# A change to a kernel

A Trainium2 kernel in raw Bass. Each change is traced through the code before it is run; then its result is given, and at the end why.

## The inputs

The reference program's inputs, by name, type and shape:

~~~text
L0_attn_x: float32 [4, 1024, 128]
L0_attn_Wq: float32 [128, 128]
L0_attn_bq: float32 [128]
L0_attn_Wk: float32 [128, 128]
L0_attn_bk: float32 [128]
L0_attn_Wv: float32 [128, 128]
L0_attn_bv: float32 [128]
L0_attn_Wo: float32 [128, 128]
L0_attn_bo: float32 [128]
L0_attn_J_attn: float32 [16, 8, 8]
L0_attn_lambda_attn: float32 []
L0_ffn_centroids: float32 [8, 128]
L0_ffn_gamma: float32 [8, 128]
L0_ffn_beta: float32 [8, 128]
L0_ffn_W1: float32 [8, 512, 128]
L0_ffn_b1: float32 [8, 512]
L0_ffn_W2: float32 [8, 128, 512]
L0_ffn_b2: float32 [8, 128]
L0_c: float32 [4, 128]
L0_wmod: float32 [128, 768]
~~~

## The kernel

This version passes the check below. Parts that the changes do not touch are left out, as marked.

~~~python
import concourse.bass as bass
from concourse import mybir
from contextlib import ExitStack
F32 = mybir.dt.float32
BF16 = mybir.dt.bfloat16
I32 = mybir.dt.int32
ALU = mybir.AluOpType
ACT = mybir.ActivationFunctionType
AX = mybir.AxisListType
B, S, D = 4, 1024, 128
H, HD = 16, 8
E, FF = 8, 512
P = 128
TB = S // P
NT = B * TB
HG = 4
NG = H // HG
GROUPS = B * NG
HALF = 512
EPS = 1e-5
BIG = 1e30
FC = FF // P
BODY_ROWS = (B - 1) * S
PHASES = ((0, (BODY_ROWS + E * (P - 1)) // P, BODY_ROWS + P, 0),
          ((BODY_ROWS + E * (P - 1)) // P, (S + E * (P - 1)) // P, S + P, E * (BODY_ROWS + P)))
SPLIT = PHASES[0][1]
SLOT_TILES = SPLIT + PHASES[1][1]
assert (SPLIT, SLOT_TILES) == (31, 46)
ROW = 2 * HD
TERMS = 6
KROWS = ROW * TERMS
MROWS = KROWS + 3
# ... lines 33 to 36 left out
def build(nc, x, Wq, bq, Wk, bk, Wv, bv, Wo, bo, J, lam, cent, gamma, beta, W1, b1, W2, b2, c, wmod, out):
    ctx = ExitStack()
    with ctx:
        def sb(name, shape, dt=F32):
            return ctx.enter_context(nc.sbuf_tensor(name, shape, dt))
        def sem(name):
            return ctx.enter_context(nc.semaphore(name))
        def dram(name, shape, dt=F32):
            return nc.dram_tensor(name, shape, dt, kind="Internal").ap()
        q_parts = dram("q_parts", [B, H, 3, ROW, S], BF16)
        k_parts = dram("k_parts", [B, H, 3, ROW, S], BF16)
# ... lines 48 to 51 left out
        X = sb("X", [P, NT, D])
        ident = sb("ident", [P, P])
        identb = sb("identb", [P, P], BF16)
# ... lines 55 to 63 stand in the diff
        bv_b = sb("bv_b", [P, D])
        bo_b = sb("bo_b", [P, D])
        silu = sb("silu", [P, 4, B])
        modT = sb("modT", [P, 2, B])
        MB = sb("MB", [P, B, 4, D])
        ga_bo = sb("ga_bo", [P, B, D])
        stat = sb("stat", [P, NT, 6])
        lnt = sb("lnt", [P, 8, NT])
# ... lines 72 to 79 left out
        OT = sb("OT", [P, 2, HALF])
# ... lines 81 to 83 left out
        arenaB = sb("arenaB", [P, 12544])
        Aap = arenaA[:, :]
        Bap = arenaB[:, :]
        stacks = Aap[:, 0:16384].bitcast(BF16).rearrange("p (r s h q) -> p r s h q", r=4, s=2, h=HG)
        SQ = lambda r, h: stacks[:, r, 0, h, :]
# ... lines 89 to 95 stand in the diff
        FB = 8192
        xs_halves = [Aap[:, at:at + U * ROWW] for at in (8192, 16384)]
# ... lines 98 to 104 left out
        YS = Aap[:, 13824:14848].rearrange("p (r d) -> p r d", r=U)
        W1C = [Aap[:, at:at + FF] for at in (FB, 14848, 15360)]
        T32 = Bap[:, 0:5120].rearrange("p (k s) -> p k s", k=5)
        T16 = Bap[:, 5120:11264].bitcast(BF16).rearrange("p (k j s) -> p k j s", k=4, j=3)
        VA = Bap[:, 11264:11264 + TB * H * VW].rearrange("p (g t h w) -> p g t h w", g=NG, t=TB, h=HG)
        wraw = Bap[:, 9216:9728].rearrange("p (n d) -> p n d", n=4)
        silu_b = Bap[:, 9728:10240].rearrange("p (b d) -> p b d", b=B)
        wm = Bap[:, 10240:11008]
        XN = T32[:, 3, :].rearrange("p (t d) -> p t d", d=D)
        NUM, DEN, AT, H2f = (T32[:, k, :] for k in range(4))
        H2 = H2f.rearrange("p (t d) -> p t d", d=D)
        PAY = Bap[:, 5120:5120 + TB * ROWW].rearrange("p (t w) -> p t w", w=ROWW)
        PAYI = Bap[:, 5120:5120 + TB * ROWW].bitcast(I32).rearrange("p (t w) -> p t w", w=ROWW)
        WOG = sb("WOG", [P, B, D])
        triu = sb("triu", [P, P], BF16)
        onesb = sb("onesb", [P, P], BF16)
        after = sb("after", [P, P], BF16)
        iotai = sb("iotai", [P, 96], I32)
        iota_f = sb("iota_f", [P, 96])
        iota_e, iota_t, iota_n = iota_f[:, 0:E], iota_f[:, 0:SLOT_TILES], iota_f[:, 48:48 + NT + 1]
# ... lines 125 to 129 left out
        base = sb("base", [P, E])
# ... lines 131 to 134 left out
        b1p = sb("b1p", [P, E * FC])
# ... lines 136 to 140 left out
        ts = Bap[:, 1100:1100 + 5 * SPLIT].rearrange("p (k t) -> p k t", k=5)
        PS = ctx.enter_context(nc.psum_tensor("PS", [P, 8, HALF], F32))
# ... lines 143 to 159 stand in the diff
        xs_in = [sem(f"xs_in{k}") for k in range(NX)]
        y_out = [sem(f"y_out{k}") for k in range(U)]
# ... lines 162 to 167 left out
        SB_, EB, MB_ = 3, 4, 2
        CHUNKS = [((0,), 4), ((0, 1, 2, 3), 0), ((1,), 4), ((0, 1), 2), ((2,), 4), ((0, 1), 3), ((3,), 4), ((2, 3), 2),
# ... lines 170 to 172 left out
        NM = len(CHUNKS)
# ... lines 174 to 177 left out
        chunk_cols = lambda k: len(CHUNKS[k][0]) * (CHUNKS[k][1] + 1) * P
        SEQ = [("m", 1, k) for k in range(EARLY, NM)] + [("m", 2, 0), ("m", 2, 1), ("T", 1, 0)] + \
# ... lines 180 to 186 stand in the diff
        LEAD = -1400
        NEWTON = 3
        MOMENTS = 6 + 3 * NEWTON
        root = lambda name, n0, at, n1=MOMENTS: tuple((at + (n - n0) // 2, "D", (name, n)) for n in range(n0, n1))
        ATT = 6
        POST_AT = {0: ((24, "D", "denominators"),),
# ... lines 193 to 196 left out
                      root("root_h", 0, ATT + 22, 6) + ((ATT + 25, "R", "S"),),
                   3: tuple(it for n in range(6) for it in ((n, "D", ("best", n)), (n, "D", ("root_h", 6 + n)))) +
# ... lines 199 to 205 stand in the diff
        def item_cost(g, n, kind, k, prep):
            dve, pe_ = (D_COST.get(k, 110), 0) if kind == "D" else R_COST[k] if kind == "R" else P_COST[PREP[k][0]] if kind == "P" else \
# ... lines 208 to 211 left out
        def schedule(prep, post, last):
            groups, n = [], 0
# ... lines 214 to 220 stand in the diff
                cost = [item_cost(g, m, kind, k, prep) for m, (kind, _, k) in enumerate(seq)]
                pace = (sum(SLOT_COST) + sum(c[1] for c in cost)) / max(1, sum(c[0] for c in cost))
                slots, clock, m = [], 0, 0
                for i in range(NU * HG):
                    clock += SLOT_COST[i]
                    while m < len(seq) and (sum(c[0] for c in cost[:m]) * pace <= clock + LEAD or i == NU * HG - 1):
                        clock += cost[m][1]
                        slots.append(i)
                        m += 1
                items = []
                for m, (kind, ahead, k) in enumerate(seq):
                    items.append((n, slots[m], kind, (g + ahead) % NG, ahead, k))
# ... lines 233 to 239 stand in the diff
        N_END = N1 + (B - 2) * PER + BODIES["last"][1]
# ... lines 241 to 257 left out
        TAIL_BANKS = ((0, None), (1, None), (0, 0), (1, 1), (0, 2), (0, 4))
# ... lines 259 to 281 left out
        TENSORS = ((0, q_parts, 0), (2, k_parts, HD), (1, k_parts, 0), (3, q_parts, HD))
        PARTS_OUT = 12 * 16
# ... lines 284 to 305 stand in the diff
                sp.wait_ge(max_used, index + 1 + MB_)
# ... lines 307 to 309 left out
            def store_half(b, g, half):
                sp.wait_ge(ot_ok, (b * NG + g) * 2 + half + 2)
                sp.dma_start(o_raw[bass.ds(b, 1), g, :, half * HALF:(half + 1) * HALF].rearrange("a p q -> (a p) q"),
                             OT[:, half, :]).then_inc(ot_out[half], 16)
            def prepared(b):
                sp.wait_ge(stored, b + 1)
                sp.sem_inc(sp_turn, 1)
# ... lines 317 to 337 stand in the diff
            def load_denominators(b):
                for half in range(2):
                    sp.wait_ge(ot_out[half], ((b + 1) * NG + 1) * 16)
                sp.dma_start(DENP[:, :], by_head(b)[:, HD, :].rearrange("k (t q) -> k t q", t=TB)).then_inc(den_in, 16)
            def store_reciprocals(b):
                sp.wait_ge(den_ok, b + 1)
                sp.dma_start(r_den[bass.ds(b, 1), :, :].rearrange("a h (t q) -> (a h t) q", t=TB), DENP[:, :]).then_inc(rden_out, 16)
# ... lines 345 to 427 left out
        def _(pool):
# ... lines 429 to 431 left out
            g.memset(mask[:, :], 0.0)
# ... lines 433 to 439 stand in the diff
            g.iota(token[:, :], [[P, NT]], base=0, channel_multiplier=1)
            g.memset(pad_row[:, 0:3 * D], 0.0)
            g.iota(pad_row[:, 3 * D:3 * D + 1].bitcast(I32), [[0, 1]], base=B * S, channel_multiplier=1).then_inc(pool_chain, 1)
# ... lines 443 to 448 stand in the diff
                            pattern=[[1, P]], channel_multiplier=-1)
# ... lines 450 to 499 stand in the diff
                xb = X[:, bass.ds(b * TB, TB), :]
                g.tensor_tensor(xb, xb, ga_bo[:, bass.ds(b, 1), :].to_broadcast([P, TB, D]), ALU.add).then_inc(res_ok, 1)
            def split_batch(b):
                for n, (k, dst, off) in enumerate(TENSORS):
                    split(b, n, split_ok)
                    pool.wait_ge(split_ok, b * 4 + n - 3)
# ... lines 506 to 538 left out
            def send_rows(b):
# ... lines 540 to 542 left out
                pool.wait_ge(sorted_out, (b + 1) * TB * 16)
# ... lines 544 to 549 stand in the diff
                split_batch(b)
# ... lines 551 to 553 left out
            for n in TILES:
                pool.wait_ge(ys_ok, n + 1)
# ... lines 556 to 565 left out
        @block.scalar
# ... lines 567 to 584 stand in the diff
            for half in range(2):
                act.sem_inc(ot_out[half], 16)
            def tanh_q(b):
                act.wait_ge(q32_ok, b + 1)
                if not (isinstance(b, int) and b == 0):
                    act.wait_ge(stored, b)
# ... lines 591 to 608 left out
            def act_steps(body):
# ... lines 610 to 614 left out
                if body != "first":
                    g = BEST_IN[body]
                    steps[g, min(NU - 1, unit_of(body, g, "D", ("best", 0)))] = [(3, sigmoid, -1)]
# ... lines 618 to 628 stand in the diff
            def evacuate(b, g, half):
                act.wait_ge(pv_ok, (b * NG + g) * NU + max(u for u in HALF_END if HALF_END[u] == half) + 1 + EB)
                act.wait_ge(ot_out[half], (b * NG + g + 1) * 16)
                a.activation(OT[:, half, :], PS[:, 7, :], ACT.Copy).then_inc(ot_ok, 1)
            def attention(b, body):
                steps = act_steps(body)
# ... lines 635 to 694 left out
        def _(pe):
            t_ = nc.tensor
# ... lines 697 to 717 stand in the diff
                if what == "X":
# ... lines 719 to 726 left out
                elif what == "V":
                    for t in range(4):
                        n = half * 4 + t
                        last = mm(PS[:, bank, t * P:(t + 1) * P], HT[:, n * P:(n + 1) * P], wT[:, 2, :], start=(t == 0),
# ... lines 731 to 736 stand in the diff
            def after_attention(b, step, bank):
                half = int(step[1]) if len(step) > 1 else 0
                if step[0] == "O":
                    if half == 0:
                        pe.wait_ge(at_ok, b + 1)
                    for t in range(4):
                        n = half * 4 + t
                        last = mm(PS[:, bank, t * P:(t + 1) * P], AT[:, n * P:(n + 1) * P],
                                  WOG[:, bass.ds(b, 1), :].rearrange("p a d -> p (a d)"), start=(t == 0), stop=True,
                                  skip_group_check=True)
                elif step[0] == "H":
                    if half == 0:
                        pe.wait_ge(h2_ok, b + 1)
                    for t in range(4):
                        last = t_.transpose(PS[:, bank, t * P:(t + 1) * P], H2[:, half * 4 + t, :], ident[:, :])
# ... lines 752 to 758 stand in the diff
                    mm(PS[:, bank, 0:TB * E], triu[:, :], ohb[:, :], start=True, stop=True, skip_group_check=True)
                    for k in range(1, TB):
                        mm(PS[:, bank, k * E:TB * E], onesb[:, :], ohb[:, 0:(TB - k) * E], start=False, stop=True,
                           skip_group_check=True)
# ... lines 763 to 765 left out
            def maximum(kind, g, k, free, bank, loads, group):
# ... lines 767 to 793 left out
                last.then_inc(max_ps, 1)
            def turn_weights(k):
# ... lines 796 to 812 stand in the diff
                qc, kb = UNITS[u]
                pe.wait_ge(exp_ok, ((b * NG + g) * NU + u + 1) * HG + SB_)
                if kb == 0:
                    pe.wait_ge(ot_ok, (b * NG + g) * 2 + qc + 1)
                off = max(0, kb - 4 * qc) * P
                for h in range(HG):
                    last = mm(PS[32 * h:32 * h + VW, 7, off:HALF],
# ... lines 820 to 827 stand in the diff
                    gi = b * NG + g
                    todo = BODIES[body][0][g]
                    for u, (qc, kb) in enumerate(UNITS):
# ... lines 831 to 837 stand in the diff
                            pe.wait_ge(exp_ok, gi * NU * HG + n + 1)
                            bank = PS[:, 4 + n % SB_, :]
                            last = mm(bank[:, off:HALF], SK(g, h)[0:MROWS, kb * P:(kb + 1) * P],
                                      SQ(g, h)[0:MROWS, qc * HALF + off:(qc + 1) * HALF], start=True, stop=True, skip_group_check=True)
                            if u in DIAG:
                                last = mm(bank[:, off:off + P], identb[:, :], after[:, :], start=False, stop=True,
                                          skip_group_check=True)
# ... lines 845 to 912 left out
        def _(dve):
            v = nc.vector
            count = [0]
            def link(ins):
                count[0] += 1
                ins.then_inc(dve_chain, 1)
                dve.wait_ge(dve_chain, count[0])
            def tt(o, a, b_, op):
                return v.tensor_tensor(o, a, b_, op)
            def moment_step(n, L, st):
                if n == 0:
                    tt(L(0), st[:, :, 1], st[:, :, 4], ALU.add)
                    tt(L(2), st[:, :, 2], st[:, :, 5], ALU.add)
                    return tt(L(1), st[:, :, 1], st[:, :, 4], ALU.subtract)
                if n == 1:
                    v.tensor_scalar(L(0), L(0), 0.5, None, ALU.mult)
                    return tt(L(3), L(1), L(1), ALU.mult)
                if n == 2:
                    return v.scalar_tensor_tensor(L(4), L(3), D / 4.0, L(2), ALU.mult, ALU.add)
                if n == 3:
                    return v.tensor_scalar(L(5), L(4), 1.0 / D, EPS, ALU.mult, ALU.add)
                if n == 4:
                    return v.tensor_scalar(L(6).bitcast(I32), L(5).bitcast(I32), 1, None, ALU.logical_shift_right)
                if n == 5:
                    return v.tensor_scalar(L(7).bitcast(I32), L(6).bitcast(I32), -1.0, float(0x5f3759df), ALU.mult, ALU.add)
                if n % 3 == 0:
                    return v.scalar_tensor_tensor(L(6), L(7), -0.5, L(7), ALU.mult, ALU.mult)
                if n % 3 == 1:
                    return tt(L(6), L(6), L(5), ALU.mult)
                return v.scalar_tensor_tensor(L(7), L(6), 1.5, L(7), ALU.add, ALU.mult)
            def normed(o, src, n):
                return v.tensor_scalar(o, src[:, bass.ds(n, 1), :].rearrange("p a d -> p (a d)"), lnt[:, 0, bass.ds(n, 1)],
# ... lines 945 to 983 stand in the diff
                    link(v.tensor_scalar(sign, gate, 0.0, 2.0, ALU.is_ge, ALU.mult))
                    v.scalar_tensor_tensor(size, gate, -1.0, gate, ALU.mult, ALU.max)
                    link(v.tensor_scalar(sign, sign, 1.0, None, ALU.subtract))
                    link(v.scalar_tensor_tensor(gate, size, 0.25, sign, ALU.max, ALU.mult))
                tt(WOG[:, :, :], MB[:, :, 0, :], wT[:, 3:4, :].to_broadcast([P, B, D]), ALU.mult)
                tt(ga_bo[:, :, :], MB[:, :, 0, :], bo_b[:, :].unsqueeze(1).to_broadcast([P, B, D]), ALU.mult).then_inc(mod_ok, 1)
                dve.wait_ge(mod_ok, 1)
# ... lines 991 to 998 left out
            def projected(b, step, bank):
                src = PS[:, bank, :]
                what, half = step[0], int(step[1])
                part = slice(half * HALF, (half + 1) * HALF)
                later = not isinstance(b, int) or b > 0
                if what == "X":
                    v.tensor_scalar(HT[:, part], src, modT[:, 1, bass.ds(b, 1)], modT[:, 0, bass.ds(b, 1)], ALU.mult, ALU.add)\
                        .then_inc(max_used, 1)
# ... lines 1007 to 1013 stand in the diff
                    if later and half == 0:
                        for g in range(NG):
                            dve.wait_ge(stack_in[g], b * 10 * 16)
# ... lines 1017 to 1047 left out
            def only_dve(b, step):
# ... lines 1049 to 1077 left out
                elif step[0] in ("root_x", "root_h"):
                    n = (AT_ROOT_X if step[0] == "root_x" else AT_ROOT_H) + step[1]
                    linked(b, n)
# ... lines 1081 to 1086 stand in the diff
                    dve.wait_ge(slots_ok, b + 1)
                    v.tensor_copy(pad_slot[:, :], base[:, :]).then_inc(pads_ok, 1)
# ... lines 1089 to 1175 left out
            def maximum(kind, place, k, index, bank, group):
# ... lines 1177 to 1213 left out
                if k == NM - 1:
# ... lines 1215 to 1225 left out
                        dve.wait_ge(m_split, group * 3 + step + 1)
# ... lines 1227 to 1249 stand in the diff
                        maximum(kind, place, k, use(body, b, i), BANKS[body][i][0] if kind != "D" else None,
                                b + 1 if kind == "P" else b - 1 if kind in "RD" else b * NG + g + ahead)
# ... lines 1252 to 1319 left out
~~~

## The check

Each version is built for the chip and then run in the instruction-level simulator with its race detector on. The run must end, and the outputs must be finite and agree with the reference within bounds. A version can fail by a data race, a semaphore race, a deadlock, NaN or inf, wrong values, a read of memory that it has not written, or a refusal by the build. The simulator fills memory that was never written with NaN and refuses most reads of bytes that still belong to an earlier tile.

## Change 1, to the kernel above

~~~diff
--- before.py
+++ after.py
@@ -55,9 +55,12 @@
         zero = sb("zero", [P, 1])
         mask = sb("mask", [P, S], BF16)
         wT = sb("wT", [P, 4, D])
-        rows = sb("rows", [64, D])
-        cols = sb("cols", [P, 64])
-        JB = sb("JB", [P, P])
+        rows = sb("rows", [22, D])
+        cols = sb("cols", [P, 22])
+        gamma_c, cent_c, c_c, bq_c, bk_c = (cols[:, a:b] for a, b in ((0, 8), (8, 16), (16, 20), (20, 21), (21, 22)))
+        b1c = sb("b1c", [P, E, FC])
+        Jr = sb("Jr", [P, HD])
+        of_head = sb("of_head", [P, H])
         JL = sb("JL", [P, P])
         lam_c = sb("lam_c", [P, 1])
         bqs = sb("bqs", [P, 1])
@@ -89,7 +92,7 @@
         SK = lambda r, h: stacks[:, r, 1, h, :]
         PT = Aap[:, 16384:24576].rearrange("p (r h q) -> p r h q", r=4, h=HG)
         W1r = Aap[:, 16384:20480].rearrange("p (k d) -> p k d", d=D)
-        W2r = Aap[:, 20480:24576].rearrange("p (k d) -> p k d", d=D)
+        W2r = Aap[:, 20480:24576].rearrange("p (e q c) -> p e c q", e=E, c=FC)
         WTs = Aap[:, 8192:16384]
         W1T = Aap[:, 0:4096]
         W2T = Aap[:, 4096:8192]
@@ -143,17 +146,17 @@
         ps2 = lambda k: PS[:, k:k + 2, :].rearrange("p a b -> p (a b)")
         (w_in, rows_in, bias_in, j_in, consts_ok, pool_chain, dve_chain, post_chain, cols_ps, cols_ok,
          silu_e, silu_ok, mod_ps, mod_ok, modT_ok, wT_ps, wT_ok, xn_ok, ht_ok, q32_ok, tanh_ok, k32_ok,
-         j32_ok, first_ok, split_step, split_ok, split0_q, split0_step, split0_ok, parts0_out, pool_turn,
+         j32_ok, first_ok, split_step, split_ok, split0_step, split0_ok, pool_turn,
          parts_out, stored, va_ok, max_ps, max_used, dve_turn, m_split, m_parts_ok, m_in, s_ps, exp_ok,
          pv_ok, ot_ok, res_ok, bn_ok, den_in, den_ok, rden_out, num_in, at_ok, h2_ok, h2t_ok, best_ok,
          alpha_t, alpha_ok, pay_ok, oh_ok, slots_ok, pool_step, sorted_out, sent, pads_ok, w1_in, w2_in, w_tr, w_ev, w_out, beta_in, b1_step, b1_ok, w_back,
-         tiles_ok, xsT_ps, xt_ok, w1_ok, h_ps, hr_ok, y_ps, ys_step, ys_ok, sp_turn, pads_out, ones_ok, route_chain, row_max, bias_ok) = [sem(n) for n in (
+         tiles_ok, xsT_ps, xt_ok, w1_ok, h_ps, hr_ok, y_ps, ys_step, ys_ok, sp_turn, pads_out, ones_ok, route_chain, row_max, bias_ok, silu3_ok, mb_ok, r1_ok, mid_ok, parts0_q, parts0_k, b1_in, first_ones) = [sem(n) for n in (
             "w_in rows_in bias_in j_in consts_ok pool_chain dve_chain post_chain cols_ps cols_ok silu_e silu_ok "
             "mod_ps mod_ok modT_ok wT_ps wT_ok xn_ok ht_ok q32_ok tanh_ok k32_ok j32_ok first_ok split_step "
-            "split_ok split0_q split0_step split0_ok parts0_out pool_turn parts_out stored va_ok max_ps "
+            "split_ok split0_step split0_ok pool_turn parts_out stored va_ok max_ps "
             "max_used dve_turn m_split m_parts_ok m_in s_ps exp_ok pv_ok ot_ok res_ok bn_ok den_in den_ok "
             "rden_out num_in at_ok h2_ok h2t_ok best_ok alpha_t alpha_ok pay_ok oh_ok slots_ok pool_step sorted_out sent "
-            "pads_ok w1_in w2_in w_tr w_ev w_out beta_in b1_step b1_ok w_back tiles_ok xsT_ps xt_ok w1_ok h_ps hr_ok y_ps ys_step ys_ok sp_turn pads_out ones_ok route_chain row_max bias_ok").split()]
+            "pads_ok w1_in w2_in w_tr w_ev w_out beta_in b1_step b1_ok w_back tiles_ok xsT_ps xt_ok w1_ok h_ps hr_ok y_ps ys_step ys_ok sp_turn pads_out ones_ok route_chain row_max bias_ok silu3_ok mb_ok r1_ok mid_ok parts0_q parts0_k b1_in first_ones").split()]
         stack_in = [sem(f"stack_in{g}") for g in range(NG)]
         x_in = [sem(f"x_in{b}") for b in range(B)]
         ot_out = [sem(f"ot_out{k}") for k in range(2)]
@@ -180,7 +183,7 @@
               [("m", 2, k) for k in range(2, EARLY)]
         PREP = ("X0", "X1", "Q0", "Q1", "K0", "K1", "V0", "V1", "J0", "J1")
         PREP_AT = tuple(9 + 2 * k for k in range(len(PREP)))
-        FIRST = [("P", 0, k) for k in range(len(PREP))] + [("m", 0, k) for k in range(NM)] + \
+        FIRST = [("P", 0, PREP.index(step)) for step in ("X0", "X1", "Q0", "Q1", "K0", "K1", "J0", "J1", "V0", "V1")] + [("m", 0, k) for k in range(NM)] + \
                 [("m", 1, 0), ("m", 1, 1), ("T", 0, 0)] + [("m", 1, k) for k in range(2, EARLY)]
         SLOT_COST = [70 * (kb >= 4 * qc) + (HALF - max(0, kb - 4 * qc) * P) * 0.87 for qc, kb in UNITS for h in range(HG)]
         POST = ("O0", "O1", "H0", "H1", "S", "C")
@@ -199,7 +202,8 @@
                       root("root_h", 12, 6) + ((8, "D", "norm_h0"), (8, "D", "weigh"), (9, "R", "C"), (10, "D", "norm_h1")) +
                       tuple((11 + n, "D", ("place", n)) for n in range(3))}
         POST_LAST = {0: ((18, "D", "denominators"),), 1: POST_AT[2], 2: POST_AT[3] + ((15, "D", "pads"),), 3: ((0, "D", "table"),)}
-        D_COST = dict(denominators=870, attended=1090, stats_x0=800, stats_x1=800, norm_x0=800, norm_x1=800, scale_h=1090,
+        STATS_AT = {g: ((4, "D", ("stats_b", b_)),) + tuple((5 + n // 2, "D", ("root_b", b_, n)) for n in range(MOMENTS)) for g, b_ in ((1, 2), (2, 3))}
+        D_COST = {("stats_b", b_): 1600 for b_ in (2, 3)} | dict(denominators=870, attended=1090, stats_x0=800, stats_x1=800, norm_x0=800, norm_x1=800, scale_h=1090,
                       shift_h=1090, stats_h0=800, stats_h1=800, norm_h0=800, norm_h1=800, weigh=80)
         R_COST = dict(O0=(580, 872), O1=(580, 872), H0=(580, 548), H1=(580, 548), S=(130, 640), C=(300, 500))
         P_COST = dict(X=(580, 548), Q=(580, 858), K=(580, 858), V=(770, 872), J=(580, 858))
@@ -214,7 +218,7 @@
             for g in range(NG):
                 seq = list(SEQ)
                 extra = [(at, "P", k) for k, at in enumerate(PREP_AT)] if g == 0 and prep else []
-                extra += (POST_LAST if last else POST_AT).get(g, ()) if post else ()
+                extra += post.get(g, ())
                 for at, kind, k in reversed(sorted(extra, key=lambda it: it[0])):
                     seq.insert(min(len(seq), at * len(SEQ) // STEPS), (kind, 0, k))
                 seq = [it for it in seq if not last or g + it[1] < NG]
@@ -233,7 +237,7 @@
                     n += kind != "D"
                 groups.append(items)
             return groups, n
-        BODIES = dict(first=schedule(True, False, False), middle=schedule(True, True, False), last=schedule(False, True, True))
+        BODIES = dict(first=schedule(True, STATS_AT, False), middle=schedule(True, POST_AT, False), last=schedule(False, POST_LAST, True))
         N0 = len(FIRST)
         PER = BODIES["middle"][1]
         N1 = N0 + BODIES["first"][1]
@@ -284,22 +288,32 @@
         @block.sync
         def _(sp):
             sp.dma_start(X[:, 0:TB, :], x[0].rearrange("(t p) d -> p t d", p=P)).then_inc(x_in[0], 16)
-            sp.dma_start(wm[:, :], wmod).then_inc(w_in, 16)
             for n, w in enumerate((Wq, Wk, Wv, Wo)):
                 sp.dma_start(wraw[:, n, :], w).then_inc(w_in, 16)
+            sp.dma_start(wm[:, :], wmod).then_inc(w_in, 16)
+            sp.dma_start(Jr[:, :], J.rearrange("h r c -> (h r) c")).then_inc(j_in, 16)
             for b in range(1, B):
                 sp.dma_start(X[:, b * TB:(b + 1) * TB, :], x[b].rearrange("(t p) d -> p t d", p=P)).then_inc(x_in[b], 16)
-            sp.wait_ge(pool_chain, 1)
-            for h in range(H):
-                sp.dma_start(JB[h * HD:(h + 1) * HD, h * HD:(h + 1) * HD], J[h]).then_inc(j_in, 16)
+            def ones(r):
+                sp.dma_start(stacks[KROWS:MROWS, r, 1, :, :], onesb[0:(MROWS - KROWS) * 32, :]).then_inc(ones_ok, 16)
+            sp.wait_ge(consts_ok, 1)
+            ones(0)
+            ones(1)
+            sp.dma_start(W1r.rearrange("p (e c) d -> p e (c d)", e=E), W1.rearrange("e (p c) d -> p e (c d)", c=FC)).then_inc(w1_in, 16)
+            sp.dma_start(Aap[:, 20480:24576].rearrange("p (e f) -> p e f", e=E), W2.rearrange("e d n -> d e n")).then_inc(w2_in, 16)
             Q_ROWS = ((0, 0, 3), (3, 0, 2), (5, 0, 1))
             K_ROWS = ((0, 0, 1), (1, 0, 1), (2, 0, 1), (3, 1, 1), (4, 1, 1), (5, 2, 1))
+            def load_side(b, g, side):
+                src, terms = ((q_parts, Q_ROWS), (k_parts, K_ROWS))[side]
+                for t, j, n in terms:
+                    sp.dma_start(stacks[t * ROW:(t + n) * ROW, g, side, :, :],
+                                 src[bass.ds(b, 1), g * HG:(g + 1) * HG, j:j + n, :, :].rearrange("a h j r q -> (a j r) h q"))\
+                        .then_inc(stack_in[g], 16)
             def load_group(b, g):
-                for side, src, terms in ((0, q_parts, Q_ROWS), (1, k_parts, K_ROWS)):
-                    for t, j, n in terms:
-                        sp.dma_start(stacks[t * ROW:(t + n) * ROW, g, side, :, :],
-                                     src[bass.ds(b, 1), g * HG:(g + 1) * HG, j:j + n, :, :].rearrange("a h j r q -> (a j r) h q"))\
-                            .then_inc(stack_in[g], 16)
+                load_side(b, g, 0)
+                load_side(b, g, 1)
+                load_values(g)
+            def load_values(g):
                 sp.dma_start(Vs[:, g, :], VA[:, g, :, :, :].rearrange("p t h w -> p (t h w)"))\
                     .then_inc(stack_in[g], 16)
             def send_maxima(g, index):
@@ -317,21 +331,23 @@
                 sp.wait_ge(va_ok, b + 1)
                 sp.sem_inc(sp_turn, 1)
             for n, (k, dst, off) in enumerate(TENSORS):
-                if n:
-                    sp.wait_ge(split0_ok, n)
-                else:
-                    sp.wait_ge(split0_q, 1)
+                sp.wait_ge(split0_ok, n + 1)
                 for j in range(3):
-                    sp.dma_start(dst[0, :, j, off:off + HD, :], T16[:, k, j, :]).then_inc(parts0_out, 16)
-            prepared(0)
-            for g in range(2):
-                load_group(0, g)
+                    sp.dma_start(dst[0, :, j, off:off + HD, :], T16[:, k, j, :]).then_inc((parts0_q, parts0_k)[n in (1, 2)], 16)
+            sp.wait_ge(parts0_k, PARTS_OUT // 2)
+            load_side(0, 0, 1)
+            sp.wait_ge(parts0_q, PARTS_OUT // 2)
+            load_side(0, 0, 0)
+            sp.wait_ge(va_ok, 1)
+            load_values(0)
+            load_group(0, 1)
             for k in range(2):
                 sp.wait_ge(w_ev, 8 * k + 8)
                 sp.dma_start(w_turned[:, k * E * FF:(k + 1) * E * FF], WTs[:, k * E * FF:(k + 1) * E * FF]).then_inc(w_out, 16)
             send_maxima(0, T_FIRST)
             sp.wait_ge(w_out, 32)
             for g in range(2, NG):
+                ones(g)
                 load_group(0, g)
             def by_head(b):
                 return o_raw[bass.ds(b, 1), :, :, :].rearrange("a g (h r) q -> (a g h) r q", h=HG)
@@ -433,7 +449,7 @@
             g.memset(triu[:, :], 1.0)
             g.memset(onesb[:, :], 1.0)
             g.memset(after[:, :], 0.0)
-            g.memset(JB[:, :], 0.0)
+            g.memset(of_head[:, :], 1.0)
             g.iota(iotai[:, 0:48], [[1, 48]], base=0, channel_multiplier=0)
             g.iota(iotai[:, 48:48 + NT + 1], [[P, NT + 1]], base=0, channel_multiplier=0)
             g.iota(iotai[:, 81:82], [[0, 1]], base=0, channel_multiplier=1)
@@ -443,6 +459,8 @@
             pool.wait_ge(pool_chain, 1)
             g.affine_select(out=ident[:, :], in_=ident[:, :], compare_op=ALU.not_equal, fill=1.0, base=0,
                             pattern=[[-1, P]], channel_multiplier=1)
+            g.affine_select(out=of_head[:, :], in_=of_head[:, :], compare_op=ALU.is_ge, fill=0.0, base=0,
+                            pattern=[[-HD, H]], channel_multiplier=1)
             g.affine_select(out=mask[:, S - P:S], in_=mask[:, S - P:S], compare_op=ALU.is_ge, fill=-BIG, base=0,
                             pattern=[[-1, P]], channel_multiplier=1)
             g.affine_select(out=after[:, :], in_=after[:, :], compare_op=ALU.is_ge, fill=-BIG, base=0,
@@ -450,50 +468,46 @@
             g.affine_select(out=triu[:, :], in_=triu[:, :], compare_op=ALU.is_gt, fill=0.0, base=0,
                             pattern=[[1, P]], channel_multiplier=-1).then_inc(pool_chain, 1)
             pool.wait_ge(pool_chain, 2)
+            g.affine_select(out=of_head[:, :], in_=of_head[:, :], compare_op=ALU.is_ge, fill=0.0, base=HD - 1,
+                            pattern=[[HD, H]], channel_multiplier=-1)
             g.tensor_copy(iota_f[:, 0:82], iotai[:, 0:82])
             g.memset(VA.rearrange("p g t h w -> p (g t h) w")[:, :, HD:VW], 1.0).then_inc(pool_chain, 1)
             pool.wait_ge(pool_chain, 3)
             g.tensor_copy(identb[:, :], ident[:, :]).then_inc(consts_ok, 1)
             pool.wait_ge(consts_ok, 1)
-            def ones(r):
-                if r:
-                    pool.wait_ge(ones_ok, r)
-                g.memset(stacks[KROWS:MROWS, r, 1, :, :], 1.0).then_inc(ones_ok, 1)
-            ones(0)
-            ones(1)
-            pool.wait_ge(ones_ok, 2)
             def split(b, n, done_sem):
                 k = TENSORS[n][0]
                 pool.wait_ge(first_ok, b * 4 + n + 1)
                 a = T32[:, k, :]
                 g.tensor_tensor(a, a, T16[:, k, 0, :], ALU.subtract).then_inc(split_step, 1)
-                done = 2 * n if isinstance(b, int) and b == 0 else b * 8 - 6 + 2 * n
+                done = b * 8 - 8 + 2 * n
                 pool.wait_ge(split_step, done + 1)
                 g.tensor_tensor(T16[:, k, 1, :], a, zero[:, 0:1].to_broadcast([P, S]), ALU.add).then_inc(split_step, 1)
                 pool.wait_ge(split_step, done + 2)
                 g.tensor_tensor(T16[:, k, 2, :], a, T16[:, k, 1, :], ALU.subtract).then_inc(done_sem, 1)
-            split(0, 0, split0_q)
-            pool.wait_ge(parts0_out, PARTS_OUT)
+            pool.wait_ge(parts0_q, PARTS_OUT // 2)
+            pool.wait_ge(parts0_k, PARTS_OUT // 2)
             pool.sem_inc(stored, 1)
             def fold_beta():
                 pool.wait_ge(beta_in, 16)
+                pool.wait_ge(b1_in, 16)
                 pool.wait_ge(w_ev, 8)
                 w1 = W1r.rearrange("p (e c) d -> p e c d", c=FC)
                 beta_b = OT[:, :, :].rearrange("p a q -> p (a q)").rearrange("p (e o d) -> p e o d", e=E, o=1).to_broadcast([P, E, FC, D])
-                g.tensor_tensor(w1, w1, beta_b, ALU.mult).then_inc(b1_step, 1)
-                n, half = 1, D // 2
+                done, chunks, half = 0, 4, D // 2
+                for k in range(4):
+                    g.tensor_tensor(w1[:, 2 * k:2 * k + 2], w1[:, 2 * k:2 * k + 2], beta_b[:, 2 * k:2 * k + 2], ALU.mult).then_inc(b1_step, 1)
                 while half:
-                    pool.wait_ge(b1_step, n)
-                    g.tensor_tensor(W1r[:, :, 0:half], W1r[:, :, 0:half], W1r[:, :, half:2 * half], ALU.add).then_inc(b1_step, 1)
-                    n, half = n + 1, half // 2
-                pool.wait_ge(b1_step, n)
-                g.tensor_tensor(b1p[:, :], W1r[:, :, 0], cols[:, 0:E * FC], ALU.add).then_inc(b1_ok, 1)
+                    done += chunks
+                    pool.wait_ge(b1_step, done)
+                    chunks = 2 if half == D // 2 else 1
+                    for k in range(chunks):
+                        part = slice(k * E * FC // chunks, (k + 1) * E * FC // chunks)
+                        g.tensor_tensor(W1r[:, part, 0:half], W1r[:, part, 0:half], W1r[:, part, half:2 * half], ALU.add).then_inc(b1_step, 1)
+                    half //= 2
+                pool.wait_ge(b1_step, done + chunks)
+                g.tensor_tensor(b1p[:, :], W1r[:, :, 0], b1c[:, :, :].rearrange("p e c -> p (e c)"), ALU.add).then_inc(b1_ok, 1)
             fold_beta()
-            pool.wait_ge(b1_ok, 1)
-            pool.wait_ge(w_out, 32)
-            ones(2)
-            ones(3)
-            pool.wait_ge(ones_ok, NG)
             def residual(b):
                 pool.wait_ge(xn_ok, b + 1)
                 pool.sem_inc(pool_turn, 1)
@@ -544,6 +558,7 @@
                 pool.sem_inc(sent, 1)
             pool.sem_inc(sent, 1)
             pool.wait_ge(mod_ok, 1)
+            pool.wait_ge(b1_ok, 1)
             residual(0)
             split_batch(1)
             with pool.Fori(2, B) as b:
@@ -567,18 +582,18 @@
         def _(act):
             a = nc.scalar
             row = lambda v: v.rearrange("(a n) -> a n", a=1)
-            for r0, src in ((0, b1.rearrange("e (c f) -> (e c) f", f=P)), (32, gamma), (40, beta), (48, cent), (56, c),
-                            (60, row(bq)), (61, row(bk))):
+            for r0, src in ((0, gamma), (8, cent), (16, c), (20, row(bq)), (21, row(bk))):
                 act.dma_start(rows[r0:r0 + src.shape[0], :], src).then_inc(rows_in, 16)
             act.dma_start(bv_b[:, :], row(bv).to_broadcast([P, D])).then_inc(bias_in, 16)
             act.dma_start(bo_b[:, :], row(bo).to_broadcast([P, D])).then_inc(bias_in, 16)
             act.dma_start(lam_c[:, :], row(lam).to_broadcast([P, 1])).then_inc(bias_in, 16)
             act.dma_start(b2_b[:, :], row(b2.rearrange("e d -> (e d)")).to_broadcast([P, E * D])).then_inc(bias_in, 16)
+            act.dma_start(b1c[:, :, :], b1.rearrange("e (p c) -> p e c", c=FC)).then_inc(b1_in, 16)
+            act.dma_start(OT[:, :, :].rearrange("p a q -> p (a q)"), row(beta.rearrange("e d -> (e d)")).to_broadcast([P, E * D])).then_inc(beta_in, 16)
             act.wait_ge(cols_ok, 1)
-            a.activation(silu[:, 0, :], cols[:, 56:60], ACT.Exp, scale=-1.0).then_inc(silu_e, 1)
-            act.dma_start(W1r, W1.rearrange("e (c f) d -> f (e c) d", f=P)).then_inc(w1_in, 16)
-            act.dma_start(OT[:, :, :].rearrange("p a q -> p (a q)"), row(beta.rearrange("e d -> (e d)")).to_broadcast([P, E * D])).then_inc(beta_in, 16)
-            act.dma_start(W2r.rearrange("p (e c) f -> p e (c f)", e=E), W2.rearrange("e d n -> d e n")).then_inc(w2_in, 16)
+            a.activation(silu[:, 0, :], c_c, ACT.Exp, scale=-1.0).then_inc(silu_e, 1)
+            act.wait_ge(wT_ps, 1)
+            a.activation(wT[:, :, :].rearrange("p n d -> p (n d)"), PS[:, 1, :], ACT.Copy).then_inc(wT_ok, 1)
             act.wait_ge(modT_ok, 1)
             act.sem_inc(exp_ok, SB_)
             act.sem_inc(ot_ok, 1)
@@ -618,11 +633,15 @@
                 return steps
             for step in (tanh_q, first_q, tanh_k, first_tanh_k, first_k, first_j):
                 step(0)
+            for n in (2, 3):
+                k = TENSORS[n][0]
+                act.wait_ge(r1_ok, n + 1)
+                a.activation(T16[:, k, 1, :], T32[:, k, :], ACT.Copy).then_inc(mid_ok, 1)
             for k in range(16):
                 act.wait_ge(w_tr, k + 1)
                 src, dst = PS[:, 4 + k % 4, :], WTs[:, k * HALF:(k + 1) * HALF]
                 if k < E:
-                    a.activation(dst, src, ACT.Identity, scale=cols[:, 32 + k:33 + k]).then_inc(w_ev, 1)
+                    a.activation(dst, src, ACT.Identity, scale=gamma_c[:, k:k + 1]).then_inc(w_ev, 1)
                 else:
                     a.activation(dst, src, ACT.Copy).then_inc(w_ev, 1)
             act.wait_ge(b1_ok, 1)
@@ -697,21 +716,23 @@
             mm = t_.matmul
             pe.sem_inc(pv_ok, EB)
             pe.wait_ge(consts_ok, 1)
-            pe.wait_ge(rows_in, 7 * 16)
-            t_.transpose(PS[:, 0, 0:62], rows[0:62, :], ident[0:62, 0:62]).then_inc(cols_ps, 1)
+            pe.wait_ge(rows_in, 5 * 16)
+            t_.transpose(PS[:, 0, 0:22], rows[:, :], ident[0:22, 0:22]).then_inc(cols_ps, 1)
             pe.wait_ge(w_in, 5 * 16)
             for n in range(4):
                 last = t_.transpose(PS[:, 1, n * P:(n + 1) * P], wraw[:, n, :], ident[:, :])
             last.then_inc(wT_ps, 1)
-            pe.wait_ge(silu_ok, 1)
+            pe.wait_ge(silu3_ok, 1)
             for k in range(2):
-                mm(PS[:, 2, k * B:(k + 1) * B], wm[:, k * D:(k + 1) * D], silu[:, 3, :], start=(k == 0), stop=True,
-                   skip_group_check=True)
-            for b in range(B):
-                last = mm(PS[:, 4 + b, :], silu_b[:, b, :], wm[:, 2 * D:6 * D], start=True, stop=True)
+                last = mm(PS[:, 2, k * B:(k + 1) * B], wm[:, k * D:(k + 1) * D], silu[:, 3, :], start=(k == 0), stop=True,
+                          skip_group_check=True)
             last.then_inc(mod_ps, 1)
             pe.wait_ge(wT_ok, 1)
-            pe.wait_ge(modT_ok, 1)
+            def modulations():
+                pe.wait_ge(silu_ok, 1)
+                for b in range(B):
+                    last = mm(PS[:, 4 + b, :], silu_b[:, b, :], wm[:, 2 * D:6 * D], start=True, stop=True)
+                last.then_inc(mod_ps, 1)
             def project(b, step, bank):
                 what, half = step[0], int(step[1])
                 part = slice(half * HALF, (half + 1) * HALF)
@@ -731,6 +752,8 @@
                                   stop=True, skip_group_check=True)
                 else:
                     if step == "Q0":
+                        if isinstance(b, int) and b == 0:
+                            pe.wait_ge(modT_ok, 1)
                         pe.wait_ge(ht_ok, b + 1)
                     last = mm(PS[:, bank, :], wT[:, "QK".index(what), :], HT[:, part], start=True, stop=True)
                 last.then_inc(max_ps, 1)
@@ -752,7 +775,7 @@
                 elif step == "S":
                     pe.wait_ge(h2t_ok, b + 1)
                     for t in range(TB):
-                        last = mm(PS[:, bank, t * E:(t + 1) * E], AT[:, t * P:(t + 1) * P], cols[:, 48:56], start=(t == 0),
+                        last = mm(PS[:, bank, t * E:(t + 1) * E], AT[:, t * P:(t + 1) * P], cent_c, start=(t == 0),
                                   stop=True, skip_group_check=True)
                 else:
                     pe.wait_ge(oh_ok, b + 1)
@@ -796,17 +819,19 @@
                 if k % 8 == 0:
                     pe.wait_ge((w1_in, w2_in)[k // 8], 16)
                 if k == 0:
-                    pe.wait_ge(mod_ok, 1)
+                    pe.wait_ge(mb_ok, 1)
                 if k >= 4:
                     pe.wait_ge(w_ev, k - 3)
                 for j in range(4):
-                    last = t_.transpose(PS[:, 4 + k % 4, j * P:(j + 1) * P], (W1r if k < 8 else W2r)[:, k % 8 * 4 + j, :], ident[:, :])
+                    last = t_.transpose(PS[:, 4 + k % 4, j * P:(j + 1) * P], W1r[:, k * 4 + j, :] if k < 8 else W2r[:, k - 8, j, :], ident[:, :])
                 last.then_inc(w_tr, 1)
             turned_weights = 0
             for i, (kind, ahead, k) in enumerate(FIRST):
                 bank, before = FIRST_BANKS[i]
                 maximum(kind, ahead, k, None if before is None else before + 1 + MB_, bank, 0, ahead)
-                for _ in range(4 if i == len(PREP) - 1 else 1 if i >= len(PREP) and turned_weights < 16 else 0):
+                if i == len(PREP) - 1:
+                    modulations()
+                for _ in range(6 if i == len(PREP) - 1 else 1 if i >= len(PREP) and turned_weights < 16 else 0):
                     turn_weights(turned_weights)
                     turned_weights += 1
             def products(b, g, u):
@@ -820,8 +845,9 @@
                               Vs[:, g, (kb * HG + h) * VW:(kb * HG + h + 1) * VW], PT[:, u % EB, h, off:HALF],
                               start=(kb == 0), stop=(u in HALF_END), skip_group_check=True)
                 last.then_inc(pv_ok, 1)
-            pe.wait_ge(ones_ok, 2)
+            pe.wait_ge(ones_ok, 2 * 16)
             pe.wait_ge(w_ev, 16)
+            pe.wait_ge(mod_ok, 1)
             def attention(b, body):
                 trail = []
                 for g in range(NG):
@@ -831,7 +857,7 @@
                         if u == 0:
                             pe.wait_ge(m_in, (gi + 1) * HG * 16)
                             if body == "first" and g == 2:
-                                pe.wait_ge(ones_ok, NG)
+                                pe.wait_ge(ones_ok, NG * 16)
                         off = max(0, kb - 4 * qc) * P
                         for h in range(HG):
                             n = u * HG + h
@@ -945,39 +971,33 @@
                                        lnt[:, 7, bass.ds(n, 1)], ALU.subtract, ALU.mult)
             dve.sem_inc(max_used, MB_)
             v.memset(block_max[:, :, :, :, :], -3e38)
-            dve.wait_ge(consts_ok, 1)
-            v.tensor_scalar(base[:, :], iota_e, float(PHASES[0][2]), None, ALU.mult)
+            def batch_stats(b):
+                dve.wait_ge(x_in[b], 16)
+                for t in range(TB):
+                    last = v.bn_stats(stat[:, b * TB + t, :], X[:, b * TB + t, :])
+                last.then_inc(bn_ok, 1)
+            def batch_root(b, n):
+                if n == 0:
+                    dve.wait_ge(bn_ok, b + 1)
+                link(moment_step(n, lambda k: lnt[:, k, b * TB:(b + 1) * TB], stat[:, b * TB:(b + 1) * TB, :]))
+            batch_stats(0)
+            for n in range(7):
+                batch_root(0, n)
             dve.wait_ge(cols_ps, 1)
-            v.tensor_copy(cols[:, 0:62], PS[:, 0, 0:62]).then_inc(cols_ok, 1)
+            v.tensor_copy(cols[:, :], PS[:, 0, 0:22]).then_inc(cols_ok, 1)
+            for n in range(7, MOMENTS):
+                batch_root(0, n)
             dve.wait_ge(cols_ok, 1)
-            v.tensor_scalar(bqs[:, :], cols[:, 60:61], HD ** -0.5, None, ALU.mult)
+            v.tensor_scalar(bqs[:, :], bq_c, HD ** -0.5, None, ALU.mult)
             dve.wait_ge(silu_e, 1)
             link(v.tensor_scalar(silu[:, 1, :], silu[:, 0, :], 1.0, None, ALU.add))
             link(v.reciprocal(silu[:, 2, :], silu[:, 1, :]))
-            link(tt(silu[:, 3, :], silu[:, 2, :], cols[:, 56:60], ALU.mult))
-            v.tensor_copy(silu_b[:, :, :], silu[:, 3, :].unsqueeze(2).to_broadcast([P, B, P])).then_inc(silu_ok, 1)
-            dve.wait_ge(wT_ps, 1)
-            v.tensor_copy(wT[:, :, :].rearrange("p n d -> p (n d)"), PS[:, 1, :]).then_inc(wT_ok, 1)
-            def statistics(b0, b1, rounds):
-                for b in range(b0, b1):
-                    dve.wait_ge(x_in[b], 16)
-                    for t in range(TB):
-                        last = v.bn_stats(stat[:, b * TB + t, :], X[:, b * TB + t, :])
-                last.then_inc(bn_ok, 1)
-                dve.wait_ge(bn_ok, rounds)
-                for n in range(MOMENTS):
-                    link(moment_step(n, lambda k: lnt[:, k, b0 * TB:b1 * TB], stat[:, b0 * TB:b1 * TB, :]))
-            statistics(0, 1, 1)
-            dve.wait_ge(j_in, H * 16)
-            dve.wait_ge(bias_in, 4 * 16)
-            v.tensor_scalar(JL[:, :], JB[:, :], lam_c[:, :], None, ALU.mult)
-            dve.wait_ge(mod_ps, 1)
-            dve.wait_ge(wT_ok, 1)
-            v.tensor_copy(modT[:, 0, :], PS[:, 2, 0:B])
-            v.tensor_scalar(modT[:, 1, :], PS[:, 2, B:2 * B], 1.0, None, ALU.add).then_inc(modT_ok, 1)
-            dve.wait_ge(modT_ok, 1)
+            tt(silu[:, 3, :], silu[:, 2, :], c_c, ALU.mult).then_inc(silu3_ok, 1)
             def conditioning():
-                link(v.tensor_copy(MB[:, :, :, :].rearrange("p b k d -> p b (k d)"), PS[:, 4:8, :]))
+                dve.wait_ge(mod_ps, 2)
+                v.tensor_copy(MB[:, :, :, :].rearrange("p b k d -> p b (k d)"), PS[:, 4:8, :]).then_inc(mb_ok, 1)
+                dve.wait_ge(mb_ok, 1)
+                v.tensor_scalar(base[:, :], iota_e, float(PHASES[0][2]), None, ALU.mult)
                 v.tensor_scalar(MB[:, :, 2, :], MB[:, :, 2, :], 1.0, None, ALU.add)
                 for k in (0, 3):
                     gate, sign, size = MB[:, :, k, :], ga_bo[:, :, :], WOG[:, :, :]
@@ -1007,7 +1027,7 @@
                 elif what == "Q":
                     v.tensor_scalar(T32[:, 0, part], src, HD ** -0.5, bqs[:, :], ALU.mult, ALU.add).then_inc(max_used, 1)
                 elif what == "K":
-                    v.tensor_scalar(T32[:, 1, part], src, cols[:, 61:62], None, ALU.add).then_inc(max_used, 1)
+                    v.tensor_scalar(T32[:, 1, part], src, bk_c, None, ALU.add).then_inc(max_used, 1)
                 elif what == "J":
                     v.tensor_copy(T32[:, 3, part], src).then_inc(max_used, 1)
                 else:
@@ -1081,6 +1101,10 @@
                     moment_step(step[1], L2, stat2).then_inc(post_chain, 1)
                 elif step[0] == "best":
                     best(b, step[1])
+                elif step[0] == "stats_b":
+                    batch_stats(step[1])
+                elif step[0] == "root_b":
+                    batch_root(step[1], step[2])
                 elif step[0] == "place":
                     place_rows(b, step[1])
                 elif step == "pads":
@@ -1227,23 +1251,61 @@
                     tt(mparts[:, :, 2, :], rest, mparts[:, :, 1, :], ALU.subtract).then_inc(m_parts_ok, 1)
             for t in range(TB):
                 norm_row(0, t)
-            def split0(n):
+            dve.wait_ge(silu3_ok, 1)
+            v.tensor_copy(silu_b[:, :, :], silu[:, 3, :].unsqueeze(2).to_broadcast([P, B, P])).then_inc(silu_ok, 1)
+            dve.wait_ge(j_in, 16)
+            dve.wait_ge(consts_ok, 1)
+            dve.wait_ge(bias_in, 4 * 16)
+            v.scalar_tensor_tensor(JL[:, :].rearrange("p (h c) -> p h c", h=H), Jr[:, :].unsqueeze(1).to_broadcast([P, H, HD]), lam_c[:, :],
+                                   of_head[:, :].unsqueeze(2).to_broadcast([P, H, HD]), ALU.mult, ALU.mult)
+            dve.wait_ge(mod_ps, 1)
+            v.tensor_copy(modT[:, 0, :], PS[:, 2, 0:B])
+            v.tensor_scalar(modT[:, 1, :], PS[:, 2, B:2 * B], 1.0, None, ALU.add).then_inc(modT_ok, 1)
+            dve.wait_ge(modT_ok, 1)
+            def rest0(n):
                 k = TENSORS[n][0]
                 dve.wait_ge(first_ok, n + 1)
-                a = T32[:, k, :]
-                steps = 2 * (n - 1)
-                tt(a, a, T16[:, k, 0, :], ALU.subtract).then_inc(split0_step, 1)
-                dve.wait_ge(split0_step, steps + 1)
-                v.tensor_copy(T16[:, k, 1, :], a).then_inc(split0_step, 1)
-                dve.wait_ge(split0_step, steps + 2)
-                tt(T16[:, k, 2, :], a, T16[:, k, 1, :], ALU.subtract).then_inc(split0_ok, 1)
-            for i, (kind, ahead, k) in enumerate(FIRST):
+                tt(T32[:, k, :], T32[:, k, :], T16[:, k, 0, :], ALU.subtract).then_inc(r1_ok, 1)
+            def middle0(n):
+                k = TENSORS[n][0]
+                dve.wait_ge(r1_ok, n + 1)
+                v.tensor_copy(T16[:, k, 1, :], T32[:, k, :]).then_inc(split0_step, 1)
+            def last0(n):
+                k = TENSORS[n][0]
+                dve.wait_ge(r1_ok, n + 1)
+                if n < 2:
+                    dve.wait_ge(split0_step, n + 1)
+                else:
+                    dve.wait_ge(mid_ok, n - 1)
+                tt(T16[:, k, 2, :], T32[:, k, :], T16[:, k, 1, :], ALU.subtract).then_inc(split0_ok, 1)
+            def first_item(i):
+                kind, ahead, k = FIRST[i]
                 maximum(kind, ahead, k, i, FIRST_BANKS[i][0], ahead)
-                if i == len(PREP) - 1:
-                    for n in range(1, 4):
-                        split0(n)
-                    conditioning()
-                    statistics(1, B, 2)
+            first_item(0)
+            first_item(1)
+            batch_stats(1)
+            for n in range(MOMENTS):
+                if n % 5 == 0:
+                    first_item(2 + n // 5)
+                batch_root(1, n)
+            first_item(5)
+            rest0(0)
+            middle0(0)
+            last0(0)
+            rest0(1)
+            first_item(6)
+            first_item(7)
+            middle0(1)
+            last0(1)
+            rest0(2)
+            rest0(3)
+            last0(2)
+            last0(3)
+            first_item(8)
+            first_item(9)
+            conditioning()
+            for i in range(len(PREP), len(FIRST)):
+                first_item(i)
             def attention(b, body):
                 for g in range(NG):
                     for n, (i, _, kind, place, ahead, k) in enumerate(BODIES[body][0][g]):
~~~

### Trace

1. Hunks in order.
   - Buffers: `rows` 64 to 22 rows, `cols` to 22 columns with named views; `JB` gone; `b1c`, `Jr`, `of_head` new.
   - `W2r` becomes a `p e c q` view of the same bytes.
   - Semaphores: the unpacked tuple and the string of names are both edited.
   - `FIRST` puts J before V; `STATS_AT`, new `D_COST` keys, `post` as a dict.
   - SP: load order, `Jr` load, `ones` by DMA, W1/W2 loads, `load_side`/`load_values`, `parts0_q`/`parts0_k`.
   - Pool: `of_head` masks, no `ones`, no split(0,0), chunked `fold_beta`, later `b1_ok` wait.
   - ACT: five row loads, `b1c` load, `wT` copy, two middle terms, `gamma_c`.
   - PE: transpose of 22 rows, `modulations()`, `mb_ok`, six weight turns, `ones_ok` times 16.
   - DVE: `batch_stats`/`batch_root`, `conditioning`, `JL` from `of_head`, `rest0`/`middle0`/`last0`, unrolled first items.

2. Small buffers. `rows` takes gamma 0..7, cent 8..15, c 16..19, bq 20, bk 21, which is 22 rows, and `rows_in` reaches 5 * 16. The views (0,8), (8,16), (16,20), (20,21), (21,22) match. b1 leaves `rows` for `b1c`, which `b1_in` guards in `fold_beta`. Space: `JB` and the narrower `cols` free 512 + 168 bytes per partition; `b1c` adds 128, `Jr` 32 and `of_head` 64. The sum shrinks.

3. Semaphore creation. Does every name on the left have a string on the right? The old left side, by printed line, is 10 + 12 + 9 + 11 + 12 + 18 + 15 = 87. The old right side, by string, is 12 + 13 + 10 + 13 + 14 + 25 = 87. They agree, as passing code requires.

4. The new left side. Its third line I count as 8 names, with only `parts0_out` gone. The last line adds `silu3_ok, mb_ok, r1_ok, mid_ok, parts0_q, parts0_k, b1_in, first_ones`, which is 8. By that count the total is 87 - 1 + 8 = 94.

5. The new right side. Its third string reads `"split_ok split0_step split0_ok pool_turn parts_out stored va_ok max_ps "`, which is 8 names where there were 10: both `split0_q` and `parts0_out` left. The last string adds the same 8. The total is 87 - 2 + 8 = 93.

6. Could another line make up the one? The lines between them are context and unchanged, and the string before them still ends in `first_ok split_step "`. The list comprehension yields one semaphore per word, so 93 values are unpacked into 94 names. Python raises ValueError at this statement. It runs unconditionally in `build`, before any engine block is traced, so no kernel exists afterwards.

7. Is `split0_q` used later? The SP wait on it becomes `sp.wait_ge(split0_ok, n + 1)`, and `split(0, 0, split0_q)` is removed. By that count the leftover name is unused, but unpacking does not depend on use.

8. Remaining places, briefly: the batch 0 splits. `last0` increments `split0_ok` in order 0, 1, 2, 3. For n = 2 and 3 it waits `mid_ok` 1 and 2, which ACT posts after `r1_ok` 3 and 4. DVE issues `rest0(2)` and `rest0(3)` before `last0(2)`, so no cycle shows there. TENSORS 1 and 2 go to `k_parts`: 2 * 3 * 16 = 96 = `PARTS_OUT // 2`, and likewise for q. All three increments of both tensors of a side are needed for 96, so these waits mean full completion.

9. Pool's `split_step`: with split(0,0) gone, batch 1 starts at `1 * 8 - 8 + 0` = 0 and waits 1 and 2. Batch 2 starts at 8, after four tensors with two steps each. The counts hold.

10. `ones(r)`: the destination is 3 partitions of 4 * 1024 bf16 = 12288 elements, and the source is 96 * 128 = 12288. The shapes differ while the counts agree; no page text rules on the builder's shape test, so this stays open. `onesb` is written before `consts_ok`, which SP awaits. Groups 2 and 3 lie in the `WTs` bytes (columns 8192 to 16383), and `sp.wait_ge(w_out, 32)` stands before them. PE waits 2 * 16 and later `NG * 16`; the first of these could only be filled by ones(0) and ones(1), unless ones(2) is already issued. ones(2) follows `w_out`, and `w_out` needs `w_ev` 8 and 16, whose source W1 and W2 loads are queued after the first two ones, but SP has no wait on `ones_ok` before ones(2). That overlap is a possible semaphore race, not a certain fault.

11. `fold_beta`: four multiplies, then a wait for 4; two adds, then a wait for 6; then single adds, each awaited. The last wait is `done + chunks` after the loop, where `chunks` is 1. Chunks touch disjoint `part` rows. The counts close.

12. PSUM and modulation: `modulations()` writes banks 4 to 7, DVE copies them and posts `mb_ok`, and `turn_weights(0)` waits `mb_ok` before it overwrites bank 4. `conditioning` waits `mod_ps` 2, posted by the second increment, and PE reaches `modulations()` without waiting on `mb_ok`. `silu_b` is written before DVE's first items, so `silu_ok` comes. `JL` has `j_in` 16, `consts_ok` and `bias_in` before its read; `of_head` is finished on Pool before `pool_chain` 3, which precedes `consts_ok`.

13. Weighing. Step 10 leaves a possible ordering doubt and an open shape question, but both come after the semaphores are created. The mismatch of 94 names and 93 values is certain and earlier than everything else. The forecast is that the build stops with an unpacking error at the semaphore statement, the nearest class being a refused build.

Verdict before the run: the build refuses it (chance of passing: 2 in 100).

### Result

The version failed with a data race.

~~~text
RaceCondition: Single-core race (core 0)
WRITE(arenaB) without proper synchronization with prior op READ(arenaB) which is PE instruction #30, but this WRITE is only synchronized with PE instructions through #21.
Prior Instruction I-5616 :  PE Matmult wait:S[silu_ok]>=1 out=[dt.float32@PS_set+2048:[[4096, 128], [1, 512]]] in=[dt.float32@arenaB_set+10496:[[12544, 128], [1, 512]], dt.float32@arenaB_set+9728:[[12544, 128], [1, 128]]] start_tensor_calc=True stop_tensor_calc=True tile_size=(128, 128) tile_position=(0, 0) 
Current Instruction I-1759 : ACT Activation wait:S[j32_ok]>=1 out=[dt.bfloat16@arenaB_set+19456:[[25088, 128], [1, 1024]]] in=[dt.float32@arenaB_set+3072:[[12544, 128], [1, 1024]], 0, 1, 0] func=ActivationFunctionType.Copy  update:S[first_ok]++1
~~~

## Trying a fix

The WRITE is ACT's first_j: bf16 offset 19456 is word 9728, so T16[:, 3, 0, :] covers words 9728 to 10239, exactly `silu_b`. The prior READ is the first matmul of `modulations()`, reading `silu_b` at 9728 and `wm` at 10496. PE instructions count 7 before FIRST, 8 for X, 4 for Q and K, 2 for J: J1 is #21. V takes #22 to #29, `modulations()` starts at #30. `j32_ok` therefore proves only #21. Calling `modulations()` after `if i == len(PREP) - 1:` set this off; formerly these matmuls preceded every projection. They must finish before J1. Calling them after K1 orders later T16 writes over `wm` too, without another wait. Step 10's `ones_ok` doubt is a second missing order: ones(2) can fill PE's count of 32.

~~~diff
--- before.py
+++ after.py
@@ -347,4 +347,5 @@
             send_maxima(0, T_FIRST)
             sp.wait_ge(w_out, 32)
+            sp.wait_ge(ones_ok, 2 * 16)
             for g in range(2, NG):
                 ones(g)
@@ -830,5 +831,5 @@
                 bank, before = FIRST_BANKS[i]
                 maximum(kind, ahead, k, None if before is None else before + 1 + MB_, bank, 0, ahead)
-                if i == len(PREP) - 1:
+                if (kind, k) == ("P", PREP.index("K1")):
                     modulations()
                 for _ in range(6 if i == len(PREP) - 1 else 1 if i >= len(PREP) and turned_weights < 16 else 0):
~~~

The modulation matmuls become PE #20 to #23 and J1 #25, so the chain to `j32_ok` covers them. DVE posts `silu_ok` before `modT_ok`, which Q0 awaits, so no cycle arises. Banks 4 to 7 were already held through all PREP items before the change. The SP wait orders ones(2) after both counted DMAs. No space is added. The main risk is a fault hidden later, in the batch 0 splits or the moved statistics. Chance of passing: 66 in 100.

The patched version passed the check.

The run confirms the patch, though not on a chip. It cures the reported race: J1 follows the modulation on PE. What it gives up is the modulation's place behind J and V. "They must finish before J1" is too strict: the read need only precede first_j's write, so another wait could serve. The 8 for X rests on left-out lines, though #30 bears it out. The `ones_ok` hunk was not tested alone.

## Why change 1 failed

Bytes that two views share may be overwritten only after the last reader of the old contents. Before the change `mod_ps`, awaited by DVE before `modT_ok`, held projection back. With the patch J1's completion carries the order: the Trainium skill states that matmuls complete in program order. On a chip only semaphores order the engines, so without the patch modulation could be computed from J's bf16 bytes. The rule behind the `ones_ok` hunk: where a `wait_ge` counts DMA increments that its engine has not yet waited for, increments not counted by it must follow it or the counted ones.

The trace in hindsight. The forecast was wrong. Steps 3 to 7 rested it on 94 names against 93 values, and step 13 called the failure certain. The message lists built, numbered instructions, so the unpacking went through, and the conclusions of steps 6 and 13 are false. The count in step 5 holds for the printed lines, but step 4 misread one: the third line of names reads `j32_ok, first_ok, split_step, split_ok, split0_step, split0_ok, pool_turn,`, which is 7 names, so `split0_q` left it too and both sides count 93.

Step 12 had the fault in hand. It says "`silu_b` is written before DVE's first items", which covers the write before the read but never asks who overwrites those bytes next. Step 8 followed the batch 0 splits without placing them in columns. The two views of arenaB, the new `FIRST` order and the place of the `modulations()` call were all printed.

Step 10's semaphore doubt was sound: no printed wait ordered the increments of `ones(2)` after those of the first two DMAs or after PE's wait, and the Trainium skill warns of DMAs in flight that share a semaphore. The message does not report it, and no run tested it alone. In the patched version SP awaits `ones_ok` at 2 * 16 before it issues `ones(2)`.

To carry over. When a change moves a read of a scratch view later, or a write of bytes it shares earlier, compute the columns of every view aliasing it and find the wait, or the program order behind a wait, that holds their next writer until that read is done.
